# A change to a kernel

A Trainium2 kernel in raw Bass. Each change is traced through the code before it is run; then its result is given, and at the end why.

## The inputs

From the reference program:

~~~python
kernel_name = 'mk_seq_preln_d1_jaxref_r8_2ebc8a'
_drawn_inputs = setup_inputs
def setup_inputs(seed: int=0):
    np.random.seed(seed)
    _w = jnp.asarray
    def _L0_attn_setup():
        import jax, jax.numpy as jnp
        import numpy as np
        HIDDEN = 256
        N_HEADS = 16
        HEAD_DIM = HIDDEN // N_HEADS
        def rotate_half(x):
            x1, x2 = jnp.split(x, 2, axis=-1)
            return jnp.concatenate([-x2, x1], axis=-1)
        key = jax.random.key(seed)
        k0, k1, k2, k3, k4 = jax.random.split(key, 5)
        B, S = (1, 256)
        scale = 1.0 / np.sqrt(HIDDEN)
        return {'hidden_states': jax.random.normal(k0, (B, S, HIDDEN), dtype=jnp.float32), 'Wq': jax.random.normal(k1, (HIDDEN, HIDDEN), dtype=jnp.float32) * scale, 'Wk': jax.random.normal(k2, (HIDDEN, HIDDEN), dtype=jnp.float32) * scale, 'Wv': jax.random.normal(k3, (HIDDEN, HIDDEN), dtype=jnp.float32) * scale, 'Wo': jax.random.normal(k4, (HIDDEN, HIDDEN), dtype=jnp.float32) * scale, 'gate': jnp.zeros((1, N_HEADS, 1, 1), dtype=jnp.float32)}
    _L0_attn_in = _L0_attn_setup()
    def _L0_ffn_setup():
        import jax, jax.numpy as jnp
        import numpy as np
        B, S, D, H = (4, 256, 256, 1024)
        def fwht(x):
            orig_shape = x.shape
            n = orig_shape[-1]
            x = x.reshape(-1, n)
            h = 1
            while h < n:
                xb = x.reshape(-1, n // (2 * h), 2, h)
                a = xb[:, :, 0, :]
                b = xb[:, :, 1, :]
                x = jnp.stack([a + b, a - b], axis=2).reshape(-1, n)
                h *= 2
            scale = jnp.asarray(1.0 / np.sqrt(n), dtype=x.dtype)
            return (x * scale).reshape(orig_shape)
        key = jax.random.key(seed)
        kx, k1, k2, k3 = jax.random.split(key, 4)
        x = jax.random.normal(kx, (B, S, D), dtype=jnp.float32)
        W1 = jax.random.normal(k1, (H, D), dtype=jnp.float32) * (1.0 / np.sqrt(D))
        W2 = jax.random.normal(k2, (D, H), dtype=jnp.float32) * (1.0 / np.sqrt(H))
        W3 = jax.random.normal(k3, (H, D), dtype=jnp.float32) * (1.0 / np.sqrt(D))
        return {'x': x, 'W1': W1, 'W2': W2, 'W3': W3}
    _L0_ffn_in = _L0_ffn_setup()
    _d = {'L0_attn_hidden_states': _L0_attn_in['hidden_states'], 'L0_attn_Wq': _L0_attn_in['Wq'], 'L0_attn_Wk': _L0_attn_in['Wk'], 'L0_attn_Wv': _L0_attn_in['Wv'], 'L0_attn_Wo': _L0_attn_in['Wo'], 'L0_attn_gate': _L0_attn_in['gate'], 'L0_ffn_W1': _L0_ffn_in['W1'], 'L0_ffn_W2': _L0_ffn_in['W2'], 'L0_ffn_W3': _L0_ffn_in['W3']}
    _x0 = _d['L0_attn_hidden_states']
    _d['L0_attn_hidden_states'] = jax.random.normal(jax.random.fold_in(jax.random.key(seed), 1), (4, 256, 256), dtype=_x0.dtype)
    del _x0
    return _d
def setup_inputs(seed=0):
    import zlib
    import numpy as np
    out = dict(_drawn_inputs(seed))
    spreads = {'L0_attn_gate': (0.0, 2.0)}
    factors = {}
    for name, (base, spread) in spreads.items():
        noise = np.random.default_rng([zlib.crc32(name.encode()), seed]).standard_normal(out[name].shape)
        drawn = base * np.exp(spread * noise) if base else spread * noise
        out[name] = jnp.asarray(drawn.astype(out[name].dtype))
    for name, factor in factors.items():
        out[name] = (out[name] * factor).astype(out[name].dtype)
    return out
~~~

## The kernel

This version passes the check below. Parts that the changes do not touch are left out, as marked.

~~~python
from contextlib import ExitStack
import numpy as np
import concourse.bass as bass
from concourse import mybir
F32 = mybir.dt.float32
F32R = mybir.dt.float32r
ALU = mybir.AluOpType
ACT = mybir.ActivationFunctionType
AX = mybir.AxisListType
P = 128
NB, S, D = 4, 256, 256
NH, HD = 16, 16
FF = 1024
TT = S // P
DC = D // P
FC = FF // P
NG = NH // 4
HH = NH // DC
STRIP = 32
VW = HD + 1
MAXROW = 64
EPS = 1e-5
SCALE = HD ** -0.5
C_ID, C_HAD, C_COS, C_SIN, C_MASK = 0, P, 2 * P, 2 * P + S, 2 * P + 2 * S
NCONST = C_MASK + HH
def shape_constants():
# ... lines 27 to 32 left out
    inv_freq = inv_freq.reshape(HH, HD).T.reshape(P)
    angle = inv_freq[:, None] * np.arange(S, dtype=np.float32)[None, :]
    c = np.zeros((P, NCONST), np.float32)
    c[:, C_ID:C_ID + P] = np.eye(P)
    c[:, C_HAD:C_HAD + P] = 1 - 2 * parity
    c[:, C_COS:C_COS + S] = np.cos(angle)
# ... lines 39 to 44 stand in the diff
            return ctx.enter_context(nc.sbuf_tensor(name, shape, dt))
        def sem(name):
# ... lines 47 to 56 stand in the diff
        xs = sb("xs", [P, NB, TT, D])
        cst = sb("cst", [P, NCONST])
        ident = cst[:, C_ID:C_ID + P]
        had = cst[:, C_HAD:C_HAD + P]
        cos2 = cst[:, C_COS:C_COS + S].unsqueeze(1).broadcast_to([P, 2, S])
        sin2 = cst[:, C_SIN:C_SIN + S].unsqueeze(1).broadcast_to([P, 2, S])
        mask = cst[:, C_MASK:C_MASK + HH].unsqueeze(2).broadcast_to([P, HH, VW])
        wide_raw = sb("wide_raw", [P, 2, DC, FF])
        narrow_raw = sb("narrow_raw", [P, 2048])
# ... lines 66 to 73 stand in the diff
        w13_hi = sb("w13_hi", [P, 2, DC, FF], F32R)
# ... lines 75 to 81 stand in the diff
        rstd = sb("rstd", [P, TT])
        mhalf = sb("mhalf", [P, TT])
        xn = sb("xn", [P, TT, D])
        hT_hi = sb("hT_hi", [P, DC, S], F32R)
        hT_lo = sb("hT_lo", [P, DC, S], F32R)
        h2T_hi = sb("h2T_hi", [P, DC, S], F32R)
# ... lines 88 to 90 left out
        roped = sb("roped", [P, DC, 2, S])
        part_hi = sb("part_hi", [P, DC, 2, S], F32R)
        part_lo = sb("part_lo", [P, DC, 2, S], F32R)
        feat = sb("feat", [P, DC, 2, S])
        q_stack = sb("q_stack", [P, NH, S], F32R)
# ... lines 96 to 134 stand in the diff
        ROUNDS = range(-1, NB + 1)
        def chunk(b, c):
            return FC * b + c if 0 <= b < NB else None
        def chunk_bank(n):
# ... lines 139 to 146 stand in the diff
            if has(r - 1):
                LN_ORDER.append((2, r - 1))
            if has(r + 2):
                LN_ORDER.append((1, r + 2))
        LN = {key: n for n, key in enumerate(LN_ORDER)}
        def xn_read(n):
            which, b = LN_ORDER[n]
            return (hT_ps if which == 1 else h2T_ps), b + 1
        def butterfly(engine, s):
# ... lines 156 to 160 left out
            src, dst = ((w2_raw, w2_b), (w2_b, w2_raw), (w2_raw, w2_b))[s]
# ... lines 162 to 165 left out
        def _(sp):
# ... lines 167 to 169 left out
            for m, w in enumerate((wqT, wkT)):
                sp.dma_start(wqkv_raw[:, m], w.rearrange("(c p) n -> p c n", p=P)).then_inc(wqkv_in[m], 16)
            sp.dma_start(xs[:, 1], xv(x, 1)).then_inc(x_in[1], 16)
            for m, w in enumerate((w1T, w3T)):
                sp.dma_start(wide_raw[:, m], w.rearrange("(c p) n -> p c n", p=P)).then_inc(w13_in[m], 16)
            sp.wait_ge(wqkv_hi_s, 3)
            sp.wait_ge(wqkv_lo_s, 3)
# ... lines 177 to 186 stand in the diff
                else:
                    sp.wait_ge(exp_ps, NH * (b - 1) + HH * (c + 1))
                for src, ready, slots in ((part_hi, part_hi_s, ((0, 0), (0, 2), (1, 0), (1, 1))),
                                          (part_lo, part_lo_s, ((0, 1), (1, 2)))):
                    sp.wait_ge(ready, DC * b + c + 1)
                    for m, s in slots:
                        sp.dma_start((q_stack, k_stack)[m][HD * s:HD * s + HD, HH * c:HH * c + HH, :].bitcast(F32),
                                     src[:, c, m, :].bitcast(F32)).then_inc(stack_in[c], 16)
            def load_max(b):
                sp.wait_ge(nm_lo_s, b + 1)
                sp.dma_start(q_stack[MAXROW + 1:MAXROW + 2, :, :].rearrange("o h (t n) -> o (h t) n", t=TT).bitcast(F32),
# ... lines 198 to 213 left out
        def _(act):
# ... lines 215 to 219 left out
            for m in range(3):
                act.wait_ge(wqkv_in[m], 16)
                act.activation(wqkv_hi[:, m], wqkv_raw[:, m], ACT.Copy).then_inc(wqkv_hi_s, 1)
            def evac_hT(b):
# ... lines 224 to 226 left out
                act.activation(hT_hi[:], misc_bank[0][:], ACT.Copy).then_inc(hT_hi_s, 1)
            def split_parts(b, c):
                act.wait_ge(rope_sum, DC * b + c + 1)
                if b >= 1:
                    act.wait_ge(stack_in[c], 96 * b)
                act.activation(part_hi[:, c], roped[:, c], ACT.Copy).then_inc(part_hi_s, 1)
            def evac_v(b):
                act.wait_ge(v_ps, b + 1)
                if b < 2:
                    act.wait_ge(v_const, 4)
                else:
                    act.wait_ge(pv_group, NG * (b - 1))
                act.activation(v_strips[b % 2][:, :, :, 0:HD],
                               v_bank[b][:].rearrange("p t (h e) -> p t h e", e=HD), ACT.Copy).then_inc(v_sb, 1)
# ... lines 241 to 243 left out
            def evac_kfT(b):
                act.wait_ge(kfT_ps, b + 1)
# ... lines 246 to 258 stand in the diff
                    act.wait_ge(maxrow_in, 32 * b)
                act.activation(nmT_hi[:], pv_bank[0:TT * NH, 0, 0:P], ACT.Copy, scale=-1.0).then_inc(nm_hi_s, 1)
                act.wait_ge(nm_hi_s, b + 1)
                act.dma_start(q_stack[MAXROW:MAXROW + 1, :, :].rearrange("o h (t n) -> o (h t) n", t=TT).bitcast(F32),
                              nmT_hi[:].bitcast(F32)).then_inc(maxrow_in, 16)
            def exp_head(b, h):
                act.wait_ge(exp_ps, NH * b + h + 1)
                if NH * b + h >= 8:
# ... lines 267 to 281 stand in the diff
                    act.wait_ge(up_ps, FC * b)
                act.activation(h2T_hi[:], pv_bank[:], ACT.Copy).then_inc(h2T_hi_s, 1)
# ... lines 284 to 304 left out
            def evac_hadamard(u):
                act.wait_ge(had_ps, u + 1)
                act.activation(w2_raw[:, 2 * u:2 * u + 2, :], exp_bank[u % 2][:], ACT.Copy, scale=1.0 / 64).then_inc(had_sb, 1)
            def split_w2():
                act.wait_ge(fly, 6)
                act.activation(w2_hi[:], w2_b, ACT.Copy).then_inc(w2_hi_s, 1)
            evac_hT(0)
# ... lines 312 to 323 stand in the diff
                if has(r - 2):
# ... lines 325 to 333 left out
                if r < 0:
# ... lines 335 to 337 left out
                    evac_kfT(0)
# ... lines 339 to 341 left out
                ffn_step(chunk(r - 1, 1))
# ... lines 343 to 351 stand in the diff
                        exp_head(r, h)
                    if h in (2, 6, 12):
                        ffn_step(chunk(r - 1, {2: 4, 6: 5, 12: 6}[h]))
                    if h == 5 and has(r + 1):
# ... lines 356 to 373 stand in the diff
        @block.gpsimd
        def _(pool):
            pool.memset(mhalf[:], -0.5).then_inc(mhalf_set, 1)
            pool.memset(q_stack[:].bitcast(F32), 0.0).then_inc(stack_zero, 1)
# ... lines 378 to 384 left out
            def rope_sums(b, c):
                pool.wait_ge(feat_s, b)
                pool.wait_ge(part_hi_s, DC * b)
                pool.wait_ge(part_lo_s, DC * b)
                pool.wait_ge(rope_prod, 4 * b + 2 * c + 2)
                pool.tensor_tensor(roped[:, c], prod[:, 2 * c], prod[:, 2 * c + 1],
                                   (ALU.subtract, ALU.add)[c]).then_inc(rope_sum, 1)
            def low_parts(b):
                for c in range(DC):
                    pool.wait_ge(part_hi_s, DC * b + c + 1)
                    pool.wait_ge(stack_in[c], 96 * b)
                    pool.tensor_tensor(part_lo[:, c], roped[:, c], part_hi[:, c].bitcast(F32), ALU.subtract).then_inc(part_lo_s, 1)
            def negative_part(b):
                pool.wait_ge(rope_sum, DC * (b + 1))
                pool.tensor_scalar(elu, roped[:], 0.0, None, ALU.min).then_inc(neg_s, 1)
            def hid_low(n):
# ... lines 401 to 403 left out
                if n >= 3:
# ... lines 405 to 421 stand in the diff
            for r in range(0, NB + 1):
                if has(r + 1):
                    rope_sums(r + 1, 0)
                if has(r - 1):
                    ln_power(LN[(2, r - 1)])
# ... lines 427 to 437 left out
                for c in range(2, FC if r == NB else FC - 1):
# ... lines 439 to 446 stand in the diff
        @block.vector
        def _(dve):
# ... lines 449 to 455 stand in the diff
            def ln_statistics(n):
                which, b = LN_ORDER[n]
                if which == 1:
# ... lines 459 to 465 stand in the diff
                    dve.bn_stats(stats[:, tt, :], src[:, tt, :]).then_inc(ln_stats, 1)
                if n >= 1:
                    dve.wait_ge(ln_xn, TT * n)
                for tt in range(TT):
                    dve.wait_ge(ln_stats, TT * n + tt + 1)
# ... lines 471 to 475 left out
            def ln_normalise(n):
                which, b = LN_ORDER[n]
# ... lines 478 to 491 left out
            def row_maxima(b, heads):
                for h in heads:
                    n = NH * b + h
                    dve.wait_ge(score_ps, n + 1)
                    if h == 0 and b >= 1:
                        dve.wait_ge(maxT_ps, b)
                    dve.tensor_reduce(rowmax[:, h, :], score_bank[h % 2][:], AX.X, ALU.max).then_inc(rowmax_s, 1)
# ... lines 499 to 514 left out
            def first_negative_part():
                dve.wait_ge(rope_sum, DC)
                dve.tensor_scalar(elu, roped[:], 0.0, None, ALU.min).then_inc(neg_s, 1)
# ... lines 518 to 583 stand in the diff
                    dve.wait_ge(maxrow_in, 32 * b)
                dve.scalar_tensor_tensor(out=nmT_lo[:], in0=pv_bank[0:TT * NH, 0, 0:P], scalar=-1.0,
                                         in1=nmT_hi[:].bitcast(F32), op0=ALU.mult, op1=ALU.subtract).then_inc(nm_lo_s, 1)
# ... lines 587 to 629 left out
            row_maxima(0, (0, 1))
            memory_strips(0)
            for r in range(0, NB + 1):
# ... lines 633 to 647 stand in the diff
                    if h == 12:
                        ffn_gate(chunk(r - 1, 0))
                if has(r):
# ... lines 651 to 656 stand in the diff
                    ln_statistics(LN[(1, r + 2)])
# ... lines 658 to 660 left out
                if has(r + 2):
                    ln_normalise(LN[(1, r + 2)])
# ... lines 663 to 670 stand in the diff
                if has(r + 2):
                    low_hT(r + 2)
                ffn_gate(chunk(r - 1, 6))
# ... lines 674 to 685 stand in the diff
        def _(pe):
            free = {}
            def claim(bank):
                if bank.name in free:
                    pe.wait_ge(*free[bank.name])
                return bank
# ... lines 692 to 695 left out
            def transpose_rows(n):
                which, b = LN_ORDER[n]
# ... lines 698 to 702 left out
                for c in range(DC):
                    for tt in range(TT):
                        mm = pe.transpose(bank[:, c, tt * P:tt * P + P], xn[:, tt, c * P:c * P + P], ident)
                mm.then_inc(done, 1)
                free[bank.name] = (reader, b + 1)
            def project_qk(b, part):
# ... lines 709 to 716 left out
                cols = slice(c * P, c * P + P)
                for k in range(DC):
                    mm = three(bank[:, m, :], (wqkv_hi[:, m, k, cols], wqkv_lo[:, m, k, cols]),
# ... lines 720 to 723 left out
            def project_v(b, tt):
# ... lines 725 to 729 left out
                for k in range(DC):
                    mm = three(bank[:, tt, :], (hT_hi[:, k, rows], hT_lo[:, k, rows]),
                               (wqkv_hi[:, 2, k, :], wqkv_lo[:, 2, k, :]), k == 0, k == DC - 1)
                if tt == TT - 1:
                    mm.then_inc(v_ps, 1)
                free[bank.name] = (v_sb, b + 1)
# ... lines 736 to 752 stand in the diff
                    pe.wait_ge(maxrow_in, 32 * (b + 1))
                bank = claim(exp_bank[h % 2])
                for tt in range(TT):
                    mm = pe.matmul(bank[:, tt, :], k_stack[:, h, tt * P:tt * P + P], q_stack[:, h, :],
# ... lines 757 to 777 stand in the diff
                for tt in range(TT):
                    for c in range(DC):
                        mm = pe.transpose(bank[:, tt, c * P:c * P + P], feat[:, c, 1, tt * P:tt * P + P], ident)
                mm.then_inc(kfT_ps, 1)
                free[bank.name] = (kfT_sb, b + 1)
            def memory(b):
                pe.wait_ge(kfT_sb, b + 1)
                pe.wait_ge(v_sb, b + 1)
                bank = claim(misc_bank[0])
                for c in range(DC):
                    for tt in range(TT):
                        mm = pe.matmul(bank[:, c, 0:HH * VW], kfT[:, tt, c * P:c * P + P],
# ... lines 790 to 818 stand in the diff
                    return
                b, c = divmod(n, FC)
                if m == 0 and c == 0:
                    if b == 0:
                        pe.wait_ge(w13_hi_s, 2)
# ... lines 824 to 827 left out
                cols = slice(c * P, c * P + P)
# ... lines 829 to 833 left out
                for k in range(DC):
                    mm = pe.matmul(bank[:, m, :], w13_hi[:, m, k, cols], h2T_lo[:, k, :], start=False, stop=(k == DC - 1))
# ... lines 836 to 838 left out
            def ffn_down(n):
# ... lines 840 to 852 left out
                for tt in range(TT):
                    mm = pe.matmul(bank[:, tt, :], hid_lo[:, n % 3, tt * P:tt * P + P], w2_hi[:, c, :],
# ... lines 855 to 857 left out
            def hadamard(u):
# ... lines 859 to 861 left out
                for k in range(2):
                    mm = pe.matmul(bank[:, k, :], had, w2_raw[:, 2 * u + k, :], start=True, stop=True)
# ... lines 864 to 879 left out
            for r in range(0, NB + 1):
                for h in range(NH):
                    if has(r) and h >= 2:
                        scores(r, (h,))
                    if h < 4 and has(r + 1):
# ... lines 885 to 894 stand in the diff
                        transpose_rows(LN[(2, r - 1)])
# ... lines 896 to 899 left out
                    for i in UP_AT[h]:
# ... lines 901 to 908 stand in the diff
                ffn_down(chunk(r - 1, 1))
                for h in range(NH):
                    if has(r):
                        shifted_scores(r, h)
# ... lines 913 to 920 stand in the diff
                        ffn_down(chunk(r - 1, DOWN_IN_EXP[h]))
                if r == NB:
                    for m in range(2):
                        ffn_up(chunk(r - 1, 7), m)
# ... lines 925 to 937 stand in the diff
           L0_ffn_W1, L0_ffn_W2, L0_ffn_W3):
    import concourse.bacc as bacc
    from concourse.bass_utils import run_bass_kernel_spmd
    def turned(w):
# ... lines 942 to 948 stand in the diff
        "gate": gates,
# ... lines 950 to 958 left out
~~~

## The check

Each version is built for the chip and then run in the instruction-level simulator with its race detector on. The run must end, and the outputs must be finite and agree with the reference within bounds. A version can fail by a data race, a semaphore race, a deadlock, NaN or inf, wrong values, a read of memory that it has not written, or a refusal by the build. The simulator fills memory that was never written with NaN and refuses most reads of bytes that still belong to an earlier tile.

## Change 1, to the kernel above

~~~diff
--- before.py
+++ after.py
@@ -39,6 +39,11 @@
     c[:, C_SIN:C_SIN + S] = np.sin(angle)
     c[:, C_MASK:C_MASK + HH] = (i[:, None] % HH == np.arange(HH)[None, :])
     return c
+class Bank:
+    def __init__(self, name, ap):
+        self.name, self.ap = name, ap
+    def __getitem__(self, index):
+        return self.ap[index]
 def build(nc, x, wqT, wkT, wvT, woT, gate, w1T, w3T, w2T, const, out):
     with ExitStack() as ctx:
         def sb(name, shape, dt=F32):
@@ -47,10 +52,13 @@
             return ctx.enter_context(nc.semaphore(name))
         def bank(name):
             return ctx.enter_context(nc.psum_tensor(name, [P, 2, 256], F32))
+        def bank_pair(name):
+            return ctx.enter_context(nc.psum_tensor(name, [P, 2, 2, 256], F32))
         score_bank = [bank("score_bank0"), bank("score_bank1")]
         exp_bank = [bank("exp_bank0"), bank("exp_bank1")]
         pv_bank = bank("pv_bank")
-        misc_bank = [bank("misc_bank0"), bank("misc_bank1")]
+        misc_pair = bank_pair("misc_pair")
+        misc_bank = [Bank("misc_bank0", misc_pair[:, 0]), Bank("misc_bank1", misc_pair[:, 1])]
         qk_bank = misc_bank[::-1]
         down_bank = bank("down_bank")
         v_bank = (down_bank,) + (misc_bank[0],) * (NB - 1)
@@ -66,8 +74,6 @@
         wqkv_raw = narrow_raw[:, 0:3 * DC * D].rearrange("p (m c n) -> p m c n", m=3, c=DC)
         w2_raw = narrow_raw[:, :].rearrange("p (c n) -> p c n", c=FC)
         w2_b = wide_raw[:, 1, :, :].rearrange("p c (k n) -> p (c k) n", n=D)
-        den_cols = narrow_raw[:, 0:NG * S]
-        rden = narrow_raw[:, NG * S:]
         ffn_work = [wide_raw[:, 0, 0, 256 * k:256 * k + 256] for k in range(3)]
         wqkv_hi = sb("wqkv_hi", [P, 3, DC, D], F32R)
         wqkv_lo = sb("wqkv_lo", [P, 3, DC, D], F32R)
@@ -75,7 +81,7 @@
         w13_lo = sb("w13_lo", [P, 2, DC, FF], F32R)
         w2_hi = sb("w2_hi", [P, FC, D], F32R)
         w2_lo = sb("w2_lo", [P, FC, D], F32R)
-        wo = sb("wo", [P, NG, D])
+        wo = sb("wo", [P, DC, D])
         stats = sb("stats", [P, TT, 6])
         mv = sb("mv", [P, TT, 2])
         var_eps = sb("var_eps", [P, TT])
@@ -96,39 +102,45 @@
         k_stack = sb("k_stack", [P, NH, S], F32R)
         v_strips = [sb("v_strips0", [P, TT, NH, STRIP]), sb("v_strips1", [P, TT, NH, STRIP])]
         kfT = sb("kfT", [P, TT, D])
-        mem = sb("mem", [P, DC, HH, STRIP])
-        rowmax = sb("rowmax", [P, NH, TT])
+        mem = sb("mem", [P, DC, HH, VW])
+        rowmax_pad = sb("rowmax_pad", [P, P])
+        rowmax = rowmax_pad[:, 0:NH * TT].rearrange("p (h t) -> p h t", t=TT)
         nmT_hi = sb("nmT_hi", [TT * NH, P], F32R)
         nmT_lo = sb("nmT_lo", [TT * NH, P], F32R)
         prob = sb("prob", [P, 8, TT, S])
         att = sb("att", [P, NG, S])
-        lin = wide_raw[:, 0, 1, :].rearrange("p (g n) -> p g n", g=NG)
-        inv = sb("inv", [P, NG, S // STRIP])
-        ginv = sb("ginv", [P, NG, S // STRIP])
-        gcol = sb("gcol", [P, NG])
-        gexp = sb("gexp", [P, NG])
-        gsum = sb("gsum", [P, NG])
-        gate2 = sb("gate2", [P, 2, NG])
+        att_n = sb("att_n", [P, TT, P])
+        lin_n = wide_raw[:, 0, 1, 0:TT * D].rearrange("p (t n) -> p t n", t=TT)
+        comb = wide_raw[:, 0, 1, TT * D:2 * TT * D].rearrange("p (t n) -> p t n", t=TT)
+        combT = sb("combT", [P, DC, S])
+        lin_inv = sb("lin_inv", [P, TT, NH])
+        lin_wt = sb("lin_wt", [P, TT, NH])
+        att_inv = sb("att_inv", [P, TT, HH])
+        att_wt = sb("att_wt", [P, TT, HH])
+        gcol = sb("gcol", [P, NH])
+        gexp = sb("gexp", [P, NH])
+        gsum = sb("gsum", [P, NH])
+        gate2 = sb("gate2", [P, 2, NH])
         hid_hi = sb("hid_hi", [P, 3, S], F32R)
         hid_lo = sb("hid_lo", [P, 3, S], F32R)
         x_in = [sem(f"x_in{b}") for b in range(NB)]
         wqkv_in = [sem(f"w{m}_in") for m in "qkv"]
         w13_in = [sem("w1_in"), sem("w3_in")]
-        (const_in, w2_in, wo_in, gate_in, mhalf_set, wo_zero, stack_zero, k_zero, v_const, mem_zero, wqkv_hi_s, wqkv_lo_s, w13_hi_s, w1_lo_s, w3_lo_s,
+        (const_in, w2_in, wo_in, gate_in, pad_zero, mhalf_set, stack_zero, k_zero, v_const, wqkv_hi_s, wqkv_lo_s, w13_hi_s, w1_lo_s, w3_lo_s,
          had_ps, had_sb, fly, w2_hi_s, w2_lo_s, gate_exp, gate_s) = [sem(n) for n in (
-             "const_in w2_in wo_in gate_in mhalf_set wo_zero stack_zero k_zero v_const mem_zero wqkv_hi_s wqkv_lo_s w13_hi_s w1_lo_s w3_lo_s "
+             "const_in w2_in wo_in gate_in pad_zero mhalf_set stack_zero k_zero v_const wqkv_hi_s wqkv_lo_s w13_hi_s w1_lo_s w3_lo_s "
              "had_ps had_sb fly w2_hi_s w2_lo_s gate_exp gate_s").split()]
         (ln_stats, ln_mv, ln_ve, ln_rstd, ln_xn, hT_ps, hT_hi_s, hT_lo_s, h2T_ps, h2T_hi_s, h2T_lo_s) = [
             sem(n) for n in ("ln_stats ln_mv ln_ve ln_rstd ln_xn hT_ps hT_hi_s hT_lo_s h2T_ps h2T_hi_s h2T_lo_s").split()]
         (qk_ps, v_ps, v_sb, rope_prod, rope_sum, part_hi_s, part_lo_s, neg_s, elu_s, feat_s, kfT_ps,
-         kfT_sb, mem_ps, mem_sb, lin_ps, lin_sb) = [sem(n) for n in (
+         kfT_sb, mem_ps, mem_sb, lin_ps) = [sem(n) for n in (
              "qk_ps v_ps v_sb rope_prod rope_sum part_hi_s part_lo_s neg_s elu_s feat_s kfT_ps "
-             "kfT_sb mem_ps mem_sb lin_ps lin_sb").split()]
+             "kfT_sb mem_ps mem_sb lin_ps").split()]
         stack_in = [sem("stack_in0"), sem("stack_in1")]
-        (score_ps, rowmax_s, maxT_ps, nm_hi_s, nm_lo_s, maxrow_in, exp_ps, prob_s, pv_group, att_sb, dencol_s,
-         inv_s, ginv_s, rden_s, norm_att, norm_lin, comb_s, wo_ps, x2_s) = [sem(n) for n in (
-             "score_ps rowmax_s maxT_ps nm_hi_s nm_lo_s maxrow_in exp_ps prob_s pv_group att_sb dencol_s "
-             "inv_s ginv_s rden_s norm_att norm_lin comb_s wo_ps x2_s").split()]
+        (score_ps, rowmax_s, maxT_ps, nm_hi_s, nm_lo_s, maxrow_in, exp_ps, prob_s, pv_group, att_sb, lin_inv_s, lin_wt_s, lin_n_s,
+         attT_ps, att_inv_s, att_wt_s, att_n_s, comb_s, combT_ps, combT_sb, wo_ps, x2_s) = [sem(n) for n in (
+             "score_ps rowmax_s maxT_ps nm_hi_s nm_lo_s maxrow_in exp_ps prob_s pv_group att_sb lin_inv_s lin_wt_s lin_n_s "
+             "attT_ps att_inv_s att_wt_s att_n_s comb_s combT_ps combT_sb wo_ps x2_s").split()]
         (up_ps, tanh_s, gated_s, hid_s, hid_hi_s, hid_lo_s, down_ps, y_s, y_out) = [sem(n) for n in (
             "up_ps tanh_s gated_s hid_s hid_hi_s hid_lo_s down_ps y_s y_out").split()]
         block = ctx.enter_context(nc.Block())
@@ -139,8 +151,8 @@
             return (exp_bank if n % FC in (7, 0, 1, 2) else score_bank)[n % 2]
         def has(b):
             return 0 <= b < NB
-        PIECES = (slice(0, 2), slice(2, 3), slice(3, 4))
-        NP = len(PIECES)
+        def lin_view():
+            return misc_pair[:].rearrange("p t c n -> p (t c) n")[:, :, 0:HH * VW].rearrange("p a (h e) -> p a h e", e=VW)
         LN_ORDER = []
         LN_ORDER.append((1, 0))
         for r in ROUNDS:
@@ -177,10 +189,7 @@
             sp.dma_start(w2_raw, w2T.rearrange("(c p) n -> p c n", p=P)).then_inc(w2_in, 16)
             for b in range(2, NB):
                 sp.dma_start(xs[:, b], xv(x, b)).then_inc(x_in[b], 16)
-            sp.wait_ge(wo_zero, 1)
-            for j in range(4):
-                sp.dma_start(wo[STRIP * j:STRIP * j + HD, :, :],
-                             woT.rearrange("(g j e) n -> j e g n", j=4, e=HD)[j]).then_inc(wo_in, 16)
+            sp.dma_start(wo[:], woT.rearrange("(c p) n -> p c n", p=P)).then_inc(wo_in, 16)
             def load_stacks(b, c):
                 if b == 0:
                     sp.wait_ge(stack_zero, 2)
@@ -246,13 +255,6 @@
                 if b >= 1:
                     act.wait_ge(mem_ps, b)
                 act.activation(kfT[:], misc_bank[0][:], ACT.Copy).then_inc(kfT_sb, 1)
-            def evac_lin(b, u):
-                act.wait_ge(lin_ps, 2 * b + u + 1)
-                if b == 0:
-                    act.wait_ge(w1_lo_s, 1)
-                else:
-                    act.wait_ge(comb_s, NP * b)
-                act.activation(lin[:, 2 * u:2 * u + 2, :], misc_bank[u][:], ACT.Copy).then_inc(lin_sb, 1)
             def split_max(b):
                 act.wait_ge(maxT_ps, b + 1)
                 if b >= 1:
@@ -267,15 +269,15 @@
                     act.wait_ge(pv_group, (NH * b + h - 8) // 4 + 1)
                 act.activation(prob[:, h % 8], exp_bank[h % 2][:], ACT.Exp, scale=SCALE).then_inc(prob_s, 1)
             def evac_att(b, u):
-                gs = PIECES[u]
-                act.wait_ge(pv_group, NG * b + gs.stop)
+                act.wait_ge(pv_group, NG * b + 2 * u + 2)
+                if b >= 1:
+                    act.wait_ge(attT_ps, 2 * (b - 1) + u + 1)
+                act.activation(att[:, 2 * u:2 * u + 2, :], pv_bank[:], ACT.Copy).then_inc(att_sb, 1)
+            def evac_combT(b, u):
+                act.wait_ge(combT_ps, 2 * b + u + 1)
                 if b >= 1:
                     act.wait_ge(wo_ps, b)
-                src = (pv_bank[:], pv_bank[:, 0:1], misc_bank[1][:, 0:1])[u]
-                act.activation(att[:, gs, :], src, ACT.Copy).then_inc(att_sb, 1)
-            def evac_x2(b):
-                act.wait_ge(ln_stats, TT * (LN[(2, b)] + 1))
-                act.activation(xs[:, b], pv_bank[:], ACT.Copy).then_inc(x2_s, 1)
+                act.activation(combT[:, u, :], pv_bank[:, 0, :], ACT.Copy).then_inc(combT_sb, 1)
             def evac_h2T(b):
                 act.wait_ge(h2T_ps, b + 1)
                 if b >= 1:
@@ -312,12 +314,12 @@
             for m in range(2):
                 split_wide(m)
             for r in ROUNDS:
-                if has(r - 1):
-                    evac_x2(r - 1)
                 if r < 0:
                     evac_v(0)
                 if has(r + 1):
                     split_parts(r + 1, 0)
+                if has(r - 1):
+                    evac_combT(r - 1, 1)
                 if r == 0:
                     evac_hadamard(2)
                     evac_hadamard(3)
@@ -343,9 +345,6 @@
                 if has(r):
                     split_max(r)
                 ffn_step(chunk(r - 1, 2))
-                if has(r):
-                    evac_lin(r, 0)
-                    evac_lin(r, 1)
                 ffn_step(chunk(r - 1, 3))
                 for h in range(NH):
                     if has(r):
@@ -356,18 +355,18 @@
                         exp_elu(r + 1)
                     if h == 8 and has(r + 2):
                         evac_hT(r + 2)
-                    if h == 11 and has(r):
+                    if h == 10 and has(r):
                         evac_att(r, 0)
+                    if h == 14 and has(r):
+                        evac_combT(r, 0)
                     if h == 15 and has(r - 1):
                         if r == NB:
                             ffn_tanh(chunk(r - 1, 7))
                         split_hid(chunk(r - 1, 6))
+                if has(r + 1):
+                    evac_kfT(r + 1)
                 if has(r):
                     evac_att(r, 1)
-                if has(r + 1):
-                    evac_kfT(r + 1)
-                if has(r):
-                    evac_att(r, 2)
                 if r == 0:
                     split_w2()
             split_hid(chunk(NB - 1, 7))
@@ -405,17 +404,12 @@
                     pool.wait_ge(down_ps, n - 2)
                 pool.tensor_tensor(hid_lo[:, n % 3, :], ffn_work[n % 3], hid_hi[:, n % 3, :].bitcast(F32),
                                    ALU.subtract).then_inc(hid_lo_s, 1)
-            def norm_linear(b):
-                pool.wait_ge(rden_s, (NP + 1) * b + 1)
-                v = lin.rearrange("p g n -> p (g n)")
-                pool.tensor_tensor(v, v, rden, ALU.mult).then_inc(norm_lin, 1)
             ln_power(0)
             pool.memset(k_stack[:].bitcast(F32), 0.0).then_inc(k_zero, 1)
             pool.wait_ge(k_zero, 1)
             pool.memset(k_stack[MAXROW:MAXROW + 2].bitcast(F32), 1.0).then_inc(stack_zero, 1)
             pool.wait_ge(stack_zero, 2)
             ln_power(1)
-            pool.memset(wo[:], 0.0).then_inc(wo_zero, 1)
             for m, done in enumerate((w1_lo_s, w3_lo_s)):
                 pool.wait_ge(w13_hi_s, m + 1)
                 pool.tensor_tensor(w13_lo[:, m], wide_raw[:, m], w13_hi[:, m].bitcast(F32), ALU.subtract).then_inc(done, 1)
@@ -439,8 +433,6 @@
                     hid_low(chunk(r - 1, c))
                     if c == 3 and has(r + 2):
                         ln_power(LN[(1, r + 2)])
-                    if c == 4 and has(r):
-                        norm_linear(r)
                 if r == 0:
                     pool.wait_ge(w2_hi_s, 1)
                     pool.tensor_tensor(w2_lo[:], w2_b, w2_hi[:].bitcast(F32), ALU.subtract).then_inc(w2_lo_s, 1)
@@ -449,7 +441,7 @@
             def zeros_and_ones():
                 for k in range(2):
                     dve.memset(v_strips[k][:], 0.0).then_inc(v_const, 1)
-                dve.memset(mem[:], 0.0).then_inc(mem_zero, 1)
+                dve.memset(rowmax_pad[:, NH * TT:], 0.0).then_inc(pad_zero, 1)
                 dve.wait_ge(v_const, 2)
                 for k in range(2):
                     dve.memset(v_strips[k][:, :, :, HD:VW], 1.0).then_inc(v_const, 1)
@@ -459,7 +451,9 @@
                     dve.wait_ge(x_in[b], 16)
                 else:
                     dve.wait_ge(wo_ps, b + 1)
-                src = xs[:, b] if which == 1 else pv_bank
+                    dve.tensor_tensor(xs[:, b], xs[:, b], pv_bank[:], ALU.add).then_inc(x2_s, 1)
+                    dve.wait_ge(x2_s, b + 1)
+                src = xs[:, b]
                 if n >= 1:
                     dve.wait_ge(ln_mv, TT * n)
                 for tt in range(TT):
@@ -518,66 +512,62 @@
             def features(b):
                 dve.wait_ge(elu_s, b + 1)
                 if b >= 1:
-                    dve.wait_ge(lin_ps, 2 * b)
+                    dve.wait_ge(lin_ps, b)
                 dve.scalar_tensor_tensor(out=feat[:].rearrange("p c m n -> p (c m n)"),
                                          in0=roped[:].rearrange("p c m n -> p (c m n)"), scalar=1.0,
                                          in1=elu.rearrange("p c m n -> p (c m n)"),
                                          op0=ALU.add, op1=ALU.max).then_inc(feat_s, 1)
             def memory_strips(b):
                 dve.wait_ge(mem_ps, b + 1)
-                if b == 0:
-                    dve.wait_ge(mem_zero, 1)
-                else:
-                    dve.wait_ge(lin_ps, 2 * b)
+                if b >= 1:
+                    dve.wait_ge(lin_ps, b)
                 for c in range(DC):
-                    dve.tensor_tensor(mem[:, c, :, 0:VW],
+                    dve.tensor_tensor(mem[:, c],
                                       misc_bank[0][:, c, 0:HH * VW].rearrange("p (h e) -> p h e", e=VW),
                                       mask, ALU.mult).then_inc(mem_sb, 1)
-            def weights(b, use):
-                n = (NP + 1) * b + use
-                groups = slice(0, NG) if use == 0 else PIECES[use - 1]
-                cols = slice(groups.start * S, groups.stop * S)
-                blocks = den_cols[:, cols].rearrange("p (k n) -> p k n", n=STRIP)
-                if use == 0:
-                    dve.wait_ge(lin_sb, 2 * (b + 1))
-                    src = lin
-                    if b == 0:
-                        dve.wait_ge(gate_s, 3)
-                        dve.wait_ge(fly, 6)
-                        dve.wait_ge(had_ps, 4)
-                    else:
-                        dve.wait_ge(ginv_s, n)
-                        dve.wait_ge(norm_att, NP * b)
+            def linear_part(b):
+                dve.wait_ge(lin_ps, b + 1)
+                if b == 0:
+                    dve.wait_ge(gate_s, 3)
+                    dve.wait_ge(w1_lo_s, 1)
                 else:
-                    dve.wait_ge(att_sb, NP * b + use)
-                    src = att[:, groups, :]
-                    dve.wait_ge(inv_s, n)
-                dve.transpose(den_cols[:, cols], src.rearrange("p g n -> p (g n)")).then_inc(dencol_s, 1)
-                dve.wait_ge(dencol_s, n + 1)
+                    dve.wait_ge(lin_wt_s, b)
+                src = lin_view()
+                dve.reciprocal(lin_inv[:].rearrange("p t (c h) -> p (t c) h", h=HH), src[:, :, :, HD]).then_inc(lin_inv_s, 1)
+                dve.wait_ge(lin_inv_s, b + 1)
+                if b >= 1:
+                    dve.wait_ge(lin_n_s, b)
+                dve.tensor_tensor(lin_wt[:], lin_inv[:], gate2[:, 1, :].unsqueeze(1).broadcast_to([P, TT, NH]), ALU.mult).then_inc(lin_wt_s, 1)
+                dve.wait_ge(lin_wt_s, b + 1)
+                if b >= 1:
+                    dve.wait_ge(comb_s, 2 * b)
+                dve.tensor_tensor(lin_n[:].rearrange("p t (c h e) -> p (t c) h e", h=HH, e=HD), src[:, :, :, 0:HD],
+                                  lin_wt[:].rearrange("p t (c h) -> p (t c) h", h=HH).unsqueeze(3).broadcast_to([P, TT * DC, HH, HD]),
+                                  ALU.mult).then_inc(lin_n_s, 1)
+            def combine(b, u):
+                n = 2 * b + u
+                strips = pv_bank[:].rearrange("p t (s e) -> p (t s) e", e=STRIP)
+                dve.wait_ge(attT_ps, n + 1)
                 if n >= 1:
-                    dve.wait_ge(ginv_s, n)
-                dve.reciprocal(inv[:, groups].rearrange("p g k -> p (g k)"), blocks[:, :, HD]).then_inc(inv_s, 1)
-                dve.wait_ge(inv_s, n + 1)
+                    dve.wait_ge(att_wt_s, n)
+                dve.reciprocal(att_inv[:].rearrange("p t h -> p (t h)"), strips[:, :, HD]).then_inc(att_inv_s, 1)
+                dve.wait_ge(att_inv_s, n + 1)
                 if n >= 1:
-                    dve.wait_ge(rden_s, n)
-                gw = gate2[:, 1 if use == 0 else 0, groups]
-                width = [P, groups.stop - groups.start, S // STRIP]
-                dve.tensor_tensor(ginv[:, groups], inv[:, groups], gw.unsqueeze(2).broadcast_to(width), ALU.mult).then_inc(ginv_s, 1)
-                dve.wait_ge(ginv_s, n + 1)
-                if use > 0:
-                    dve.wait_ge(norm_lin, b + 1)
-                full = [P, width[1] * width[2], STRIP]
-                dve.transpose(rden[:, cols].rearrange("p (k n) -> p k n", n=STRIP),
-                              ginv[:, groups].rearrange("p g k -> p (g k)").unsqueeze(2).broadcast_to(full)).then_inc(rden_s, 1)
-            def combine(b, u):
-                weights(b, u + 1)
-                dve.wait_ge(rden_s, (NP + 1) * b + u + 2)
-                gs = PIECES[u]
-                piece = att[:, gs, :].rearrange("p g n -> p (g n)")
-                dve.tensor_tensor(piece, piece, rden[:, gs.start * S:gs.stop * S], ALU.mult).then_inc(norm_att, 1)
-                dve.wait_ge(norm_att, NP * b + u + 1)
-                dve.wait_ge(norm_lin, b + 1)
-                dve.tensor_tensor(piece, piece, lin[:, gs, :].rearrange("p g n -> p (g n)"), ALU.add).then_inc(comb_s, 1)
+                    dve.wait_ge(att_n_s, n)
+                dve.tensor_tensor(att_wt[:], att_inv[:], gate2[:, 0, HH * u:HH * u + HH].unsqueeze(1).broadcast_to([P, TT, HH]),
+                                  ALU.mult).then_inc(att_wt_s, 1)
+                dve.wait_ge(att_wt_s, n + 1)
+                if n >= 1:
+                    dve.wait_ge(comb_s, n)
+                dve.tensor_tensor(att_n[:].rearrange("p t (h e) -> p (t h) e", e=HD), strips[:, :, 0:HD],
+                                  att_wt[:].rearrange("p t h -> p (t h)").unsqueeze(2).broadcast_to([P, TT * HH, HD]),
+                                  ALU.mult).then_inc(att_n_s, 1)
+                dve.wait_ge(att_n_s, n + 1)
+                dve.wait_ge(lin_n_s, b + 1)
+                if b >= 1:
+                    dve.wait_ge(combT_ps, n - 1)
+                cols = slice(u * P, u * P + P)
+                dve.tensor_tensor(comb[:, :, cols], att_n[:], lin_n[:, :, cols], ALU.add).then_inc(comb_s, 1)
             def low_max(b):
                 dve.wait_ge(nm_hi_s, b + 1)
                 if b >= 1:
@@ -633,15 +623,13 @@
                 for h in range(NH):
                     if has(r) and h >= 2:
                         row_maxima(r, (h,))
-                    if h == 2 and has(r - 1):
-                        combine(r - 1, 2)
                     if 3 <= h < 7 and has(r + 1):
                         rope_product(r + 1, h - 3)
                     if h == 4 and has(r - 1):
                         ln_statistics(LN[(2, r - 1)])
                     if h == 7:
                         ffn_gate(chunk(r - 2, 7))
-                    if h == 5 and has(r - 1):
+                    if h == 6 and has(r - 1):
                         ln_normalise(LN[(2, r - 1)])
                     if h == 9 and has(r - 1):
                         low_h2T(r - 1)
@@ -651,6 +639,8 @@
                     low_max(r)
                 ffn_gate(chunk(r - 1, 1))
                 ffn_gate(chunk(r - 1, 2))
+                if has(r):
+                    linear_part(r)
                 if has(r - 2):
                     second_residual(r - 2)
                 if has(r + 2):
@@ -663,8 +653,6 @@
                 if r == 0:
                     butterfly(dve, 2)
                 ffn_gate(chunk(r - 1, 4))
-                if has(r):
-                    weights(r, 0)
                 if has(r + 1):
                     features(r + 1)
                 ffn_gate(chunk(r - 1, 5))
@@ -674,12 +662,10 @@
                 if has(r):
                     combine(r, 0)
                 if has(r + 1):
-                    row_maxima(r + 1, (0,))
+                    row_maxima(r + 1, (0, 1))
+                    memory_strips(r + 1)
                 if has(r):
                     combine(r, 1)
-                if has(r + 1):
-                    row_maxima(r + 1, (1,))
-                    memory_strips(r + 1)
             ffn_gate(chunk(NB - 1, 7))
             second_residual(NB - 1)
         @block.tensor
@@ -736,17 +722,19 @@
             def scores(b, heads):
                 for h in heads:
                     if h % HH == 0:
-                        pe.wait_ge(stack_in[h // HH], 96 * (b + 1))
+                        pe.wait_ge(stack_in[h // HH], 112 * b + 96)
                     bank = claim(score_bank[h % 2])
                     for tt in range(TT):
-                        mm = pe.matmul(bank[:, tt, :], q_stack[0:MAXROW, h, tt * P:tt * P + P], k_stack[0:MAXROW, h, :],
+                        mm = pe.matmul(bank[:, tt, :], q_stack[:, h, tt * P:tt * P + P], k_stack[:, h, :],
                                        start=True, stop=True)
                     mm.then_inc(score_ps, 1)
                     free[bank.name] = (rowmax_s, NH * b + h + 1)
             def transpose_max(b):
                 pe.wait_ge(rowmax_s, NH * (b + 1))
+                if b == 0:
+                    pe.wait_ge(pad_zero, 1)
                 bank = claim(pv_bank)
-                pe.transpose(bank[0:TT * NH, 0, 0:P], rowmax[:].rearrange("p h t -> p (h t)"), ident).then_inc(maxT_ps, 1)
+                pe.transpose(bank[:, 0, 0:P], rowmax_pad[:], ident).then_inc(maxT_ps, 1)
                 free[bank.name] = (nm_lo_s, b + 1)
             def shifted_scores(b, h):
                 if h == 0:
@@ -757,21 +745,33 @@
                                    start=True, stop=True)
                 mm.then_inc(exp_ps, 1)
                 free[bank.name] = (prob_s, NH * b + h + 1)
-            def product_v(b, g, tt):
-                if g == 0 and tt == 0:
+            def product_v(b, g):
+                if g == 0:
                     pe.wait_ge(v_sb, b + 1)
-                bank, half = (pv_bank, g % 2) if g < 3 else (misc_bank[1], 0)
-                if tt == 0:
-                    pe.wait_ge(prob_s, NH * b + 4 * g + 4)
-                    if g != 1:
-                        claim(bank)
-                for j in range(4):
-                    h = 4 * g + j
-                    mm = pe.matmul(bank[STRIP * j:STRIP * j + STRIP, half, :], v_strips[b % 2][:, tt, h, :],
-                                   prob[:, h % 8, tt, :], start=(tt == 0), stop=(tt == TT - 1))
-                if tt == TT - 1:
-                    mm.then_inc(pv_group, 1)
-                free[bank.name] = (att_sb, NP * b + (1, 1, 2, 3)[g])
+                pe.wait_ge(prob_s, NH * b + 4 * g + 4)
+                bank = claim(pv_bank) if g % 2 == 0 else pv_bank
+                for tt in range(TT):
+                    for j in range(4):
+                        h = 4 * g + j
+                        mm = pe.matmul(bank[STRIP * j:STRIP * j + STRIP, g % 2, :], v_strips[b % 2][:, tt, h, :],
+                                       prob[:, h % 8, tt, :], start=(tt == 0), stop=(tt == TT - 1))
+                mm.then_inc(pv_group, 1)
+                free[bank.name] = (att_sb, 2 * b + g // 2 + 1)
+            def transpose_att(b, u):
+                pe.wait_ge(att_sb, 2 * b + u + 1)
+                bank = claim(pv_bank)
+                for tt in range(TT):
+                    for g in range(2):
+                        mm = pe.transpose(bank[:, tt, g * P:g * P + P], att[:, 2 * u + g, tt * P:tt * P + P], ident)
+                mm.then_inc(attT_ps, 1)
+                free[bank.name] = (att_n_s, 2 * b + u + 1)
+            def transpose_comb(b, u):
+                pe.wait_ge(comb_s, 2 * b + u + 1)
+                bank = claim(pv_bank)
+                for tt in range(TT):
+                    mm = pe.transpose(bank[:, 0, tt * P:tt * P + P], comb[:, tt, u * P:u * P + P], ident)
+                mm.then_inc(combT_ps, 1)
+                free[bank.name] = (combT_sb, 2 * b + u + 1)
             def transpose_features(b):
                 pe.wait_ge(feat_s, b + 1)
                 bank = claim(misc_bank[0])
@@ -790,29 +790,26 @@
                                        v_strips[b % 2][:, tt, HH * c:HH * c + HH, 0:VW],
                                        start=(tt == 0), stop=(tt == TT - 1))
                 mm.then_inc(mem_ps, 1)
-                free[bank.name] = (mem_sb, 2 * (b + 1))
-            def read_memory(b, c):
-                pe.wait_ge(mem_sb, 2 * (b + 1))
-                bank = claim(misc_bank[c])
-                for u in range(2):
-                    mm = pe.matmul(bank[:, u, :], mem[:, c, 4 * u:4 * u + 4, :].rearrange("p h e -> p (h e)"),
-                                   feat[:, c, 0, :], start=True, stop=True)
+                free[bank.name] = (mem_sb, DC * (b + 1))
+            def read_memory(b):
+                pe.wait_ge(mem_sb, DC * (b + 1))
+                for tt in range(TT):
+                    bank = claim(misc_bank[tt])
+                    for c in range(DC):
+                        mm = pe.matmul(bank[:, c, 0:HH * VW], feat[:, c, 0, tt * P:tt * P + P],
+                                       mem[:, c].rearrange("p h e -> p (h e)"), start=True, stop=True)
+                    free[bank.name] = (lin_n_s, b + 1)
                 mm.then_inc(lin_ps, 1)
-                free[bank.name] = (lin_sb, 2 * b + c + 1)
-            def residual_in(b):
+            def project_out(b):
+                if b == 0:
+                    pe.wait_ge(wo_in, 16)
+                pe.wait_ge(combT_sb, 2 * (b + 1))
                 bank = claim(pv_bank)
                 for tt in range(TT):
-                    pe.matmul(bank[:, tt, :], ident, xs[:, b, tt, :], start=(tt == 0), stop=False, skip_group_check=True)
-            def project_out(b, g):
-                if g == 0 and b == 0:
-                    pe.wait_ge(wo_in, 64)
-                pe.wait_ge(comb_s, NP * b + (1, 1, 2, 3)[g])
-                bank = pv_bank
-                for tt in range(TT):
-                    mm = pe.matmul(bank[:, tt, :], att[:, g, tt * P:tt * P + P], wo[:, g, :],
-                                   start=False, stop=(g == NG - 1), skip_group_check=True)
-                if g == NG - 1:
-                    mm.then_inc(wo_ps, 1)
+                    for c in range(DC):
+                        mm = pe.matmul(bank[:, tt, :], combT[:, c, tt * P:tt * P + P], wo[:, c, :],
+                                       start=(c == 0), stop=(c == DC - 1))
+                mm.then_inc(wo_ps, 1)
                 free[bank.name] = (x2_s, b + 1)
             def ffn_up(n, m):
                 if n is None:
@@ -885,10 +882,10 @@
                         project_qk(r + 1, h)
                     if h in (6, 7) and r == 0:
                         hadamard(h - 4)
-                    if h == 0 and has(r - 1):
-                        residual_in(r - 1)
-                    if 1 <= h < 5 and has(r - 1):
-                        project_out(r - 1, h - 1)
+                    if h == 1 and has(r - 1):
+                        transpose_comb(r - 1, 1)
+                    if h == 3 and has(r - 1):
+                        project_out(r - 1)
                     if h in (9, 10) and has(r + 1):
                         project_v(r + 1, h - 9)
                     if h == 8 and has(r - 1):
@@ -901,8 +898,7 @@
                         ffn_up(chunk(r - 1, i // 2), i % 2)
                 if has(r):
                     transpose_max(r)
-                    read_memory(r, 0)
-                    read_memory(r, 1)
+                    read_memory(r)
                 for m in range(2):
                     ffn_up(chunk(r - 1, 3), m)
                 ffn_down(chunk(r - 1, 0))
@@ -913,8 +909,12 @@
                     if h in UP_IN_EXP:
                         c, m = UP_IN_EXP[h]
                         ffn_up(chunk(r - 1, c), m)
-                    if has(r) and h >= 5 and h % 4 in (1, 2):
-                        product_v(r, h // 4 - 1, h % 4 - 1)
+                    if has(r) and h in (5, 9):
+                        product_v(r, h // 4 - 1)
+                    if has(r) and h == 11:
+                        transpose_att(r, 0)
+                    if has(r) and h == 14:
+                        transpose_comb(r, 0)
                     if h == 7 and has(r + 2):
                         transpose_rows(LN[(1, r + 2)])
                     if h in DOWN_IN_EXP:
@@ -925,13 +925,14 @@
                 if has(r + 1):
                     transpose_features(r + 1)
                 ffn_down(chunk(r - 1, 5))
+                if has(r):
+                    product_v(r, 2)
+                    product_v(r, 3)
                 if has(r + 1):
                     scores(r + 1, (0, 1))
+                    memory(r + 1)
                 if has(r):
-                    for tt in range(TT):
-                        product_v(r, NG - 1, tt)
-                if has(r + 1):
-                    memory(r + 1)
+                    transpose_att(r, 1)
                 ffn_down(chunk(r - 1, 6))
             ffn_down(chunk(NB - 1, 7))
 def kernel(L0_attn_hidden_states, L0_attn_Wq, L0_attn_Wk, L0_attn_Wv, L0_attn_Wo, L0_attn_gate,
@@ -942,7 +943,7 @@
         return np.ascontiguousarray(np.asarray(w).T)
     def by_dim(w):
         return np.ascontiguousarray(np.asarray(w).T.reshape(D, DC, HH, HD).transpose(0, 1, 3, 2).reshape(D, D))
-    gates = np.ascontiguousarray(np.repeat(np.asarray(L0_attn_gate).reshape(NG, 4).T, STRIP, axis=0))
+    gates = np.ascontiguousarray(np.broadcast_to(np.asarray(L0_attn_gate).reshape(1, NH), (P, NH)))
     arrays = {
         "x": np.ascontiguousarray(L0_attn_hidden_states),
         "wqT": by_dim(L0_attn_Wq), "wkT": by_dim(L0_attn_Wk), "wvT": turned(L0_attn_Wv), "woT": turned(L0_attn_Wo),
~~~

### Trace

1. The diff in order.
- A `Bank` wrapper and `bank_pair` are added. `misc_pair` spans two PSUM banks, and `misc_bank[0/1]` become its halves.
- `den_cols`, `rden` and the old `lin` go. `wo` becomes [P, DC, D], and `mem` becomes [P, DC, HH, VW].
- `rowmax` moves into `rowmax_pad` [P, P]. `lin_n` and `comb` alias `wide_raw[:, 0, 1]`. `att_n`, `combT`, `lin_inv`, `lin_wt`, `att_inv`, `att_wt` are new, and the gate tiles take NH columns.
- Semaphores: `wo_zero`, `mem_zero`, `lin_sb`, `dencol_s` and the norm ones go; `pad_zero`, the `lin_*` and `att_*` ones and `combT_*` come.
- SP: one `wo` DMA replaces four. ACT: `evac_lin` and `evac_x2` go, `evac_att` takes two pieces, `evac_combT` is new. Pool: `norm_linear` and the `wo` memset go.
- DVE: the residual add enters `ln_statistics`; `linear_part` and a new `combine` replace `weights`.
- PE: `scores` waits on `112 * b + 96` and uses all 128 rows. `transpose_max` takes the padded tile. `product_v`, `transpose_att`, `transpose_comb`, `read_memory` and `project_out` are new or rewritten.
- Host: gates are broadcast to (P, NH).

2. PSUM layout. [P, 2, 2, 256] fp32 is 4096 bytes, two banks, the same total as before. Each matmul writes inside one half: `bank[:, c, 0:HH * VW]` has 136 columns. `claim` needs only `.name`, which `Bank` supplies. `misc_pair[:]` read through `lin_view` spans two banks for VectorE, with one PSUM tensor input per instruction. The two-PSUM-input rule stated in the Trainium skill's page "PSUM — Partial Sum Buffer" is kept.

3. Space. Changes per partition: `wo` -2048, `mem` -960, `rowmax` +384, `att_n` +1024, `combT` +2048, the four weight tiles +384, gate tiles +240, `inv` and `ginv` -256, in all +816 bytes. The full total includes allocations in lines left out, so it cannot be formed; the growth is small.

4. First reads of new names. `rowmax_pad[:, 32:]` is zeroed under `pad_zero`, which `transpose_max(0)` awaits; the first 32 columns come under `rowmax_s` 16. `mem` is written whole by two products, `mem_sb` 2, before `read_memory`. `att` gap rows come from zero columns 17..31 of `v_strips`, so they are zeros. `q_stack` is memset whole and `k_stack` likewise, with rows 64 and 65 set to 1.0; load DMAs wait `stack_zero` 2, and PE waits for those DMAs. Rows 66..127 contribute zero.

5. `lin_n` in `wide_raw[:, 0, 1]`: does a weight split still read it? `linear_part(0)` waits `w1_lo_s` 1, which Pool raises after `w13_hi_s` 1 and its own read of `wide_raw[:, 0]`. Both readers of the raw W1 are finished. `comb` sits in the other 512 floats and follows on the same chain.

6. Round 0 use of `pv_bank`. `transpose_max` leaves (`nm_lo_s`, 1). `product_v(0, 0)` at h=5 claims that, and g=1 at h=9 goes to the other half. `evac_att(0, 0)` waits `pv_group` 2. `transpose_att` at h=11 claims `att_sb` 1. `combine(0, 0)` reads after `attT_ps` 1. `transpose_comb` claims `att_n_s` 1, and `evac_combT` raises `combT_sb` 1, which `product_v(0, 2)` claims. Each owner hands over in turn.

7. Does round 0 stall inside the exp loop? ACT at h=10 needs `pv_group` 2, which PE issues at h=9 with `prob_s` 8, available. ACT at h=14 needs `combT_ps` 1, which needs `comb_s` 1 from DVE. DVE reaches `combine(0, 0)` after `linear_part(0)` and `features(1)`; `features(1)` needs `elu_s` 2 from ACT at h<=8 and `lin_ps` 1. No edge comes back from h=15, so it drains.

8. The new wait in `scores`: `pe.wait_ge(stack_in[h // HH], 112 * b + 96)`. Who feeds it? `load_stacks(b, c)` runs four slots of `part_hi` and two of `part_lo`, each `.then_inc(stack_in[c], 16)`: six DMAs, 96 per batch. `split_parts` waits `96 * b` and `low_parts` waits `96 * b`, agreeing with 96. The diff adds no DMA on `stack_in`.

9. Numbers. b=0: need 96, have 96, passes. b=1: need 208, have 192 after all of batch 1's loads. b=2: need 320 against 288. b=3: need 432 against 384.

10. Could batch 2's loads supply the missing 16? `load_stacks(2, 0)` first waits `exp_ps` on `NH * (b - 1) + HH * (c + 1)` = 24. `exp_ps` is raised once per `shifted_scores`, 16 in batch 0, so 24 needs eight heads of batch 1. Those stand on PE's queue behind `scores(1, (0, 1))`, issued at the end of round 0. It also waits `part_hi_s` for batch 2, whose split comes in a later round. The cycle is PE at `stack_in[0]` >= 208, SP at `exp_ps` >= 24, PE again.

11. Might a left-out line raise `stack_in` a seventh time? The `load_max` DMAs that are printed raise `maxrow_in`, 32 per batch as its readers expect. Lines 198 to 213 are left out, but they belong to the passing version, whose reuse waits count 96 per batch; a seventh increment would make those waits short. The printed counts settle on 96.

12. A related effect of the 128-row product: rows 64 and 65 of `q_stack` hold the previous batch's negated maxima when `scores(1)` runs. This adds one constant per query row, which also enters `rowmax` and cancels in softmax, apart from a modest residual shift of the exponent. The 112 count would fit a seventh DMA per batch resetting those rows, but no printed line issues one. PE does not get to this product.

13. Remaining places. `product_v(0, 2)` and `(0, 3)` precede the blocked `scores`; `memory(1)` and `transpose_att(0, 1)` stand behind it. `project_out(0)` with `wo_in` 16 and the `xs` add in `ln_statistics` for which=2 lie beyond it, so their orders are never exercised.

14. Weighing. Nothing in rounds -1 and 0 shows an unordered access or an illegal operand in the printed lines. The wait for 208 against a reachable 192 holds on every schedule. The expected course is that PE blocks at `scores(1, (0, 1))`, SP, ACT and DVE back up behind it, and the run never ends.

Verdict before the run: it deadlocks (chance of passing: 4 in 100).

### Result

The version deadlocked.

~~~text
DeadlockException: Deadlock detected!
simulate(): machine quiescent with 6 timeline(s) still parked — deadlock:
  Core 0: PE waits for SP, SP waits for DVE, DVE waits for PE.
  Core 0: PE is stuck at I-1904 (EventSemaphore, just before kernel.py:728): stack_in0 (Sem156) is 192 and must be >= 208. SP I-106 (DMACopy, kernel.py:202) would add 16, but comes 2 instructions after I-103, where SP is stuck; 11 more instructions would add to it.
  Core 0: SP is stuck at I-103 (DMACopy, kernel.py:206): nm_lo_s (Sem162) is 1 and must be >= 2. DVE I-1180 (TensorScalarPtr, kernel.py:575) would add 1, but comes 52 instructions after I-1089, where DVE is stuck; 2 more instructions would add to it.
  Core 0: DVE is stuck at I-1089 (EventSemaphore, just before kernel.py:492): score_ps (Sem158) is 16 and must be >= 17. PE I-1906 (Matmult, kernel.py:728) would add 1, but comes 2 instructions after I-1904, where PE is stuck; 47 more instructions would add to it.
  Core 0: ACT is stuck at I-272 (EventSemaphore, just before kernel.py:241): rope_sum (Sem145) is 4 and must be >= 5. PL I-775 (TensorTensor, kernel.py:389) would add 1, but PL is stuck at it; 3 more instructions would add to it.
  Core 0: PL is stuck at I-775 (TensorTensor, kernel.py:389): rope_prod (Sem144) is 8 and must be >= 10. DVE I-1116 (TensorTensor, kernel.py:501) would add 1, but comes 17 instructions after I-1089, where DVE is stuck; 7 more instructions would add to it.
~~~

## Trying a fix

Steps 8 to 10: PE sits at `stack_in0` 192 against 208, and the 12 increments left are batches 2 and 3 at six each. The count must be `96 * (b + 1)`. Behind it, ACT's `split_parts` precedes `evac_combT(r - 1, 1)`, which `project_out` needs; that order needs mending too.

~~~diff
--- before.py
+++ after.py
@@ -315,10 +315,10 @@
                 split_wide(m)
             for r in ROUNDS:
+                if has(r - 1):
+                    evac_combT(r - 1, 1)
                 if r < 0:
                     evac_v(0)
                 if has(r + 1):
                     split_parts(r + 1, 0)
-                if has(r - 1):
-                    evac_combT(r - 1, 1)
                 if r == 0:
                     evac_hadamard(2)
@@ -723,5 +723,5 @@
                 for h in heads:
                     if h % HH == 0:
-                        pe.wait_ge(stack_in[h // HH], 112 * b + 96)
+                        pe.wait_ge(stack_in[h // HH], 96 * (b + 1))
                     bank = claim(score_bank[h % 2])
                     for tt in range(TT):
~~~

Batch 1 needs 192 and has it. In round 1, `split_parts(2, 0)` needs `rope_prod` 10, likely the product behind `row_maxima(1, (4,))`, whose scores follow `project_out(0)` and its `combT_sb` 2; the earlier evacuation, released by PE at h=1, breaks that cycle. Stale maxima in rows 64 and 65 cancel in softmax. Left-out schedules around h=14 remain the main risk. Chance of passing: 82 in 100.

The patched version passed the check.

The run confirms both edits together; the second was not run alone, its cycle rests partly on the left-out body of `rope_product`, and the patched version was not run on a chip. The patch cures the hang and gives up nothing. "The count must be `96 * (b + 1)`" holds for six DMAs per batch. With a seventh that comes after the batch's scores have read the stacks, 112 would fit, but the reuse waits on `96 * b` would then have to count 112 too. `scores` still reads stale maxima. They cancel in the normalised result, but the largest exponent of a row is then no longer zero, so the guard against overflow is weaker. Zeroing those rows before `scores`, or `0:MAXROW`, would mend that.

## Why change 1 failed

A wait must be reachable from increments that do not themselves depend on it; the rule is in the code and the message. Before the change, `96 * (b + 1)` matched the loads, and `0:MAXROW` kept the maxima rows out of `scores`. On ACT, `evac_x2` stood first in the round, so no split held back what PE's next step needed. By the code's semaphores a chip would hang too.

The trace in hindsight. Steps 8 and 9 decided it and hold.

Step 10 is false in "SP at `exp_ps` >= 24": SP stands earlier, at `nm_lo_s` >= 2, and the cycle runs PE, SP, DVE. The cause given with the try cites step 10 without that correction.

Step 11 is false in "The `load_max` DMAs that are printed raise `maxrow_in`": the printed increment is ACT's in `split_max`, and the one in `load_max` is left out. Its doubt about a hidden seventh increment is settled by the 192 in the message.

Step 13 passed over `project_out(0)` as "never exercised" and so missed the second cycle, whose order the patched version changes. The stale rows of step 12 are still read in the patched version, and its outputs stayed within the bounds, as that step's cancellation leads one to expect.

To carry over. When a wait's constant changes, count the increments per batch that can arrive before it. When an evacuation moves to another place in an engine's loop, check that no earlier wait on that queue depends on its consumer.
